# A change to a kernel

A Trainium2 kernel in raw Bass. Each change is traced through the code before it is run; then its result is given, and at the end why.

## The inputs

The reference program's inputs, by name, type and shape:

~~~text
L0_attn_a_x: float32 [1, 1024, 256]
L0_attn_a_norm_w: float32 [256]
L0_attn_a_wq: float32 [2048, 256]
L0_attn_a_wk: float32 [2048, 256]
L0_attn_a_wv: float32 [2048, 256]
L0_attn_a_wo: float32 [256, 2048]
L0_attn_a_qA: float32 [16, 256]
L0_attn_a_qB: float32 [2048, 16]
L0_attn_a_kA: float32 [16, 256]
L0_attn_a_kB: float32 [2048, 16]
L0_attn_a_vA: float32 [16, 256]
L0_attn_a_vB: float32 [2048, 16]
L0_attn_a_oA: float32 [16, 2048]
L0_attn_a_oB: float32 [256, 16]
L0_attn_b_Wq: float32 [256, 2048]
L0_attn_b_Wk: float32 [256, 512]
L0_attn_b_Wv: float32 [256, 512]
L0_attn_b_Wo: float32 [2048, 256]
L0_ffn_gate_w: float32 [16, 256]
L0_ffn_w_gate: float32 [16, 176, 256]
L0_ffn_w_up: float32 [16, 176, 256]
L0_ffn_w_down: float32 [16, 256, 176]
L0_ffn_sw_gate: float32 [352, 256]
L0_ffn_sw_up: float32 [352, 256]
L0_ffn_sw_down: float32 [256, 352]
~~~

## The kernel

This version passes the check below. Parts that the changes do not touch are left out, as marked.

~~~python
from contextlib import ExitStack
import numpy as np
import concourse.bass as bass
from concourse import mybir
F32 = mybir.dt.float32
F32R = mybir.dt.float32r
BF16 = mybir.dt.bfloat16
U32 = mybir.dt.uint32
ALU = mybir.AluOpType
ACT = mybir.ActivationFunctionType
AX = mybir.AxisListType
P = 128
# ... lines 13 to 30 left out
NG = 8
# ... lines 32 to 76 left out
def build(nc, d, out):
    ctx = ExitStack()
    with ctx:
        def sb(name, shape, dt=F32, c=ctx):
            return c.enter_context(nc.sbuf_tensor(name, shape, dt))
        sem = Sems(nc, ctx)
# ... lines 83 to 247 left out
                qt_lo = sb("qt_lo", [P, 2, HALF], F32R, over)
            raw = sb("raw", [P, 2, HALF], c=own)
# ... lines 250 to 258 left out
            vst = sb("vst", [P, 2, NT, 2 * DB], F32R, own)
            pb_low = sb("pb_low", [P, 6, P], c=own)
            pb_odd = sb("pb_odd", [P, 26, P], c=own)
            wvb = pb_odd[:, 0:8, :].rearrange("p (c a) k -> p c (a k)", c=NC)
            pt_hi = sb("pt_hi", [P, 3, HALF], F32R, own)
            pt_lo = sb("pt_lo", [P, 3, HALF], F32R, own)
            wsw_hi, wsw_lo = (pt_hi[:, n, :].rearrange("p (c a) -> p c a", c=NC) for n in range(2))
            o_low = sb("o_low", [DB, HALF], c=own)
            nmb = sb("nmb", [P, 2, NT], c=own)
            rsb = sb("rsb", [P, 2, NT], c=own)
            rib = sb("rib", [P, 2, NT], c=own)
            maskb = sb("maskb", [P, P], BF16, own)
            ot_b = sb("ot_b", [P, 2, HA, HALF], c=own)
            vb = ot_b[:, 0, :, :].rearrange("p (g k) (t d) -> p g k t d", k=2, d=DB)[:, :, 1, :, :]
        ot = {"a": ot_a, "b": ot_b}
        wo = {"a": wo_a, "b": wo_b}
        ot_hi = {"a": ot_hi_a, "b": ot_hi_b}
        ot_lo = {"a": ot_lo_a, "b": ot_lo_b}
        wos = {"a": wos_a, "b": wos_b}
        zbuf = nc.dram_tensor("zbuf", (NT * P, D), F32).ap()
        ybuf = nc.dram_tensor("ybuf", (NT * TILE_ROWS + NBP * P, D), F32).ap()
        def slot_of(s, n):
            return (n - N_SH + FIRST_SLOT[s]) % NE
        def slot(s, n):
            at = slot_of(s, n) * SLOT
            return w_ex[:, at:at + SLOT]
        def raw_tile(n):
            r = RAW_SLOT[n]
            if r < 2:
                return raw_w[:, r, :]
            return raw_x[:, r - 2, 0:XW]
        def pb(par, t):
            if t < 3:
                flat, at = pb_low[:, :, :].rearrange("p n k -> p (n k)"), (0, 1, 3)[t]
            elif t == 3:
                flat, at = yt[:, :, :].rearrange("p a n -> p (a n)"), 11
            elif par:
                flat, at = pb_odd[:, :, :].rearrange("p n k -> p (n k)"), (0, 5, 11, 18)[t - 4]
            elif t < 6:
                flat, at = yt[:, :, :].rearrange("p a n -> p (a n)"), (0, 5)[t - 4]
            else:
                flat, at = z[:, :, :].rearrange("p a n -> p (a n)"), (0, 7)[t - 6]
            return flat[:, P * at:P * (at + t + 1)]
        def after(engine, name, n):
            if not isinstance(n, int) or n > 0:
                engine.wait_ge(sem(name), n)
        def all_pairs(engine, head):
            for h in range(-3, 4):
                head(h // 2, h // 2 % 2, h % 2)
            with engine.Fori(1, HA // 4 - 1) as quad:
                for k in range(2):
                    for u in range(2):
                        head(2 * quad + k, k, u)
# ... lines 312 to 324 stand in the diff
            for n in range(NT // 2):
                sp.dma_start(x[:, 2 * n:2 * n + 2, :],
                             d["x"][2 * n:2 * n + 2].rearrange("t p d -> p t d")).then_inc(sem(f"x_loaded{n // 2}"), 16)
            sp.dma_start(idf[:, :], d["idf"]).then_inc(sem("ident_loaded"), 16)
            sp.dma_start(idb[:, :], d["idb"]).then_inc(sem("ident_loaded"), 16)
            sp.dma_start(norm_w[:, :], d["norm_w"]).then_inc(sem("ident_loaded"), 16)
            sp.dma_start(la[:, :, :], d["la"]).then_inc(sem("ident_loaded"), 16)
            def load_head(h, u, guard):
                if guard:
                    sp.wait_ge(sem("a_weff"), h - 1)
                sp.dma_start(lb[:, u, :], d["lb"][h]).then_inc(sem(f"wa_loaded{u}"), 16)
                sp.dma_start(wa[:, u, :, :, :], d["wa"][h]).then_inc(sem(f"wa_loaded{u}"), 16)
            load_head(0, 0, False)
            load_head(1, 1, False)
            sp.dma_start(rope[:, :, :], d["rope_a"]).then_inc(sem("a_consts"), 16)
            sp.dma_start(maska[:, :, :], d["maska"]).then_inc(sem("a_consts"), 16)
            with sp.Fori(1, HA // 2) as i:
                for u in range(2):
                    load_head(2 * i + u, u, True)
            def out_proj(s, w, lora):
                if s == "a":
                    sp.wait_ge(sem("a_weff"), HA)
                else:
                    sp.wait_ge(sem("b_rot"), 6 * NG)
                if lora:
                    sp.dma_start(ob[:, :], d["ob"]).then_inc(sem("a_consts"), 16)
                for h in range(HA):
                    u = h % WO_RING
                    if h >= WO_RING:
                        sp.wait_ge(sem(f"{s}_woe" if lora else f"{s}_wo_lo"), h - WO_RING + 1)
                    sp.dma_start(wo[s][:, u, :], d[w][h]).then_inc(sem(f"{s}_wo_loaded{u}"), 16)
                    if lora:
                        sp.dma_start(oa[:, u, :], d["oa"][h]).then_inc(sem(f"{s}_wo_loaded{u}"), 16)
            def ffn(s, before):
                def load(n):
                    r = RAW_SLOT[n]
                    if r in RAW_SLOT[:n]:
                        last = max(m for m in range(n) if RAW_SLOT[m] == r)
                        sp.wait_ge(sem(f"{s}_w_hi"), since(s, "w_hi") + high_parts(last))
                        if last < POOL_LO:
                            sp.wait_ge(sem(f"{s}_w_lo"), since(s, "w_lo") + 2 * (last + 1))
                        else:
                            sp.wait_ge(sem(f"{s}_w_lod"), since(s, "w_lod") + 2 * (last + 1 - POOL_LO))
                    elif r >= 2:
                        sp.wait_ge(sem(f"{s}_gu"), since(s, "gu") + 2 * NSH)
                        sp.wait_ge(sem(f"{s}_logits"), since(s, "logits") + 2)
                    if n < N_SH:
                        sp.dma_start(raw_w[:, n, 0:SH_PART], d["wsh"][n]).then_inc(sem(f"{s}_raw{n}"), 16)
                    else:
                        sp.dma_start(raw_tile(n), d["wx"][n - N_SH]).then_inc(sem(f"{s}_raw{r}"), 16)
                sp.wait_ge(sem(f"{before}_oacc"), HA)
                load(0)
                sp.dma_start(wg[:, :, :], d["wg"]).then_inc(sem(f"{s}_consts"), 16)
                sp.dma_start(ie[:, :], d["ie"]).then_inc(sem(f"{s}_consts"), 16)
                for n in range(1, OUT_SPLITS):
                    load(n)
                sp.wait_ge(sem(f"{before}_oacc"), 2 * HA)
                sp.dma_start(cf[:, :], d["cf"]).then_inc(sem(f"{s}_kc"), 16)
                sp.dma_start(cb[:, :], d["cb"]).then_inc(sem(f"{s}_kc"), 16)
                for n in range(OUT_SPLITS, N_W):
                    load(n)
            def gather_back(s):
                for u in range(YB_RING):
                    sp.wait_ge(sem(f"{s}_sca{u}"), since(s, f"sca{u}") + 16 * uses(u, YB_RING))
                tiles = ybuf[0:NT * TILE_ROWS, :].rearrange("(t r) e -> t r e", r=TILE_ROWS)
                for n in range(NT // 2):
                    sp.dma_start(yg[:, 2 * n:2 * n + 2, :],
                                 tiles[2 * n:2 * n + 2, 0:TOPK * P, :].rearrange("t (p k) e -> p t (k e)", k=TOPK)).then_inc(
                        sem(f"{s}_{BACK[n]}"), 16)
            out_proj("a", "wo_a", True)
            ffn("f", "a")
            sp.wait_ge(sem("f_down"), NSH + 39 + 1)
            sp.dma_start(wvb[:, :, :], d["wvb"]).then_inc(sem("b_wv_loaded"), 16)
            sp.dma_start(wsw[:, :, :], d["wsw"]).then_inc(sem("b_wv_loaded"), 16)
            sp.wait_ge(sem("f_w_lod"), 2 * (N_W - POOL_LO))
            sp.dma_start(wb[:, :, :], d["wb"][0]).then_inc(sem("wb_loaded"), 16)
            sp.wait_ge(sem("f_down"), NM)
            sp.dma_start(maskb[:, :], d["maskb"]).then_inc(sem("b_consts"), 16)
            gather_back("f")
            sp.dma_start(rope[:, :, :], d["rope_b"]).then_inc(sem("b_consts"), 16)
            def load_group(g):
                sp.wait_ge(sem("b_w_hi"), g)
                sp.wait_ge(sem("b_w_lo"), g)
# ... lines 408 to 413 stand in the diff
            def stack(n, piece, r):
                pair, at = piece // 2 - 1, slice(HALF * (piece % 2), HALF * (piece % 2) + HALF)
                sp.wait_ge(sem("b_lo"), n + 1)
                for part, src, dst, which in ((qt_hi, 0, 0, 0), (qt_lo, 0, 64, 0), (qt_lo, 64, 0, 1), (qt_hi, 64, 64, 1)):
                    sp.dma_start(qh[dst:dst + 64, pair, which, at].bitcast(F32),
                                 part[src:src + 64, r, :].bitcast(F32)).then_inc(
                        sem(f"b_stacked{piece}"), 16)
            def group(g, gp):
                if not (isinstance(g, int) and g == NG - 1):
                    n = 6 * (g + 1)
                    for piece in range(4):
                        swap(n + piece, piece % 2)
                    stack(n + 2, 2, 0)
                    stack(n + 3, 3, 1)
                    if not (isinstance(g, int) and g >= NG - 2):
                        load_group(g + 2)
                    swap(n + 4, 0)
                    swap(n + 5, 1)
                    stack(n + 4, 4, 0)
                    stack(n + 5, 5, 1)
            load_group(1)
            swap(4, 0)
            swap(5, 1)
            stack(4, 4, 0)
            stack(5, 5, 1)
            all_groups(sp, group)
            out_proj("b", "wo_b", False)
            ffn("g", "b")
            gather_back("g")
            for n in range(NT // 2):
                sp.wait_ge(sem("g_added"), since("g", "added") + 2 * n + 2)
                sp.dma_start(out[2 * n:2 * n + 2].rearrange("t p d -> p t d"),
                             x[:, 2 * n:2 * n + 2, :]).then_inc(sem("stored"), 16)
            sp.wait_ge(sem("stored"), 16 * (NT // 2))
        @block.vector
        def _(dve):
            v = nc.vector
            v.memset(xt_hi[:, :, 0:PAD].bitcast(F32), 0.0)
            v.memset(xt_hi[:, :, PAD + T:TP].bitcast(F32), 0.0)
            v.memset(xt_lo[:, :, 0:PAD].bitcast(F32), 0.0)
            v.memset(xt_lo[:, :, PAD + T:TP].bitcast(F32), 0.0)
            v.memset(kr[:, :, 0:PAD], 0.0)
            v.memset(pa[:, :, KW:2 * P], 0.0)
            v.memset(negh[:, :, :], -0.5).then_inc(sem("padded"), 1)
            def variance(s, half):
                me = sem(f"{s}_ln")
                for t in range(4 * half, 4 * half + 4):
                    dve.wait_ge(me, since(s, "ln") + 4 * half + t + 1)
                    v.bn_aggr(mv[:, t, :], stats[:, t, :]).then_inc(me, 1)
                dve.wait_ge(me, since(s, "ln") + 8 * half + 8)
                four = slice(4 * half, 4 * half + 4)
                ins = v.tensor_scalar(var[:, 0, four], mv[:, four, 1], LN_EPS, None, ALU.add)
                if s == "a":
                    ins.then_inc(sem("a_var_eps"), 1)
# ... lines 468 to 560 left out
            def head_a(i, ip, u):
                for kind, dh, n in steps_a(("weff", "rope", "max", "inv"), i, u):
                    h = 2 * i + u + dh
                    if kind == "weff":
                        if isinstance(h, int) and h < 2:
# ... lines 566 to 575 left out
                if isinstance(i, int) and 0 <= 2 * i + u < 4:
# ... lines 577 to 832 left out
                            elif t0 == 6:
                                norm_lo("b", 0, ACC["f"][1])
                    if s == "f" and t0 == 2:
                        mean_square("b", "f", 0)
                        variance("b", 0)
            ffn("f", "a")
            mean_square("b", "f", 1)
            variance("b", 1)
            dve.wait_ge(sem("b_consts"), 32)
            def cos_b(n, piece, r=None, bank=7):
                dve.wait_ge(sem("b_raw"), n + 1 - TURNED_BY_PE)
                after(dve, "b_lo", n - 1)
                half = piece % 2
                v.tensor_tensor(ra[:, half if r is None else r, :], ps[:, bank, :], rope[:, 0, HALF * half:HALF * half + HALF],
                                ALU.mult).then_inc(sem("b_cos"), 1)
            def low_b(n, kp, piece, r=None):
                dve.wait_ge(sem("b_hi"), n + 1)
                half = piece % 2
                r = half if r is None else r
                if piece < 2:
                    at = slice(HALF * half, HALF * half + HALF)
                    ins = v.tensor_tensor(kh[:, kp, 1, at], ra[:, r, :], kh[:, kp, 0, at].bitcast(F32),
                                          ALU.subtract)
                else:
                    ins = v.tensor_tensor(qt_lo[:, r, :], ra[:, r, :], qt_hi[:, r, :].bitcast(F32), ALU.subtract)
                ins.then_inc(sem("b_lo"), 1)
            def row_max_b(h, par, i):
                t = SCORE_TILES[i]
                dve.wait_ge(sem("b_scores"), NT * h + i + 1)
                b = 2 * (i % 2)
                v.tensor_reduce(nmb[:, par, i:i + 1],
                                ps[:, b:b + 2, :].rearrange("p b k -> p (b k)")[:, 0:P * (t + 1)],
                                AX.X, ALU.max, negate=True).then_inc(sem("b_max"), 1)
            def row_inv_b(h, par, i):
                dve.wait_ge(sem("b_exp"), NT * h + i + 1)
                after(dve, "b_pn", NT * h + i - 2 * NT + 1)
                v.reciprocal(rib[:, par, i - 1:i + 1], rsb[:, par, i - 1:i + 1]).then_inc(sem("b_inv"), 2)
            def pt_lo_b(h, s):
                c = CHB * h + s
                first, n = chunk_columns(s)
                dve.wait_ge(sem("b_pt_hi"), c + 1)
                after(dve, "b_prod", c - 2)
                at = slice(P * first, P * first + P * n)
                v.tensor_tensor(pt_lo[:, s % 3, at], ps[:, 4 + s % 2, at], pt_hi[:, s % 3, at].bitcast(F32),
                                ALU.subtract).then_inc(sem("b_pt_lo"), 1)
            def o_add(h, hh, g, bank):
                dve.wait_ge(sem("b_o_low"), 2 * h + bank - 6 + 1)
                half = 7 - bank
                r = 64 * (hh % 2)
                v.tensor_tensor(ot_b[r:r + 64, half, 2 * g + hh // 2, :],
                                ps[0:64, bank, :], o_low[:, :], ALU.add).then_inc(sem("b_ot"), 1)
            def head(g, gp, hh):
                for kind, dh, i in steps(("max", "inv", "pt_lo", "o_add", "cos", "low"), g, hh):
                    h = QPG * g + hh + dh
                    piece = 6 * (g + 1 + dh) + i
                    if kind == "max":
                        row_max_b(h, (hh + dh) % 2, i)
                    elif kind == "inv" and i % 2:
                        row_inv_b(h, (hh + dh) % 2, i)
                    elif kind == "pt_lo":
                        pt_lo_b(h, i)
                    elif kind == "o_add":
                        o_add(h, head_at(g, gp, hh, dh)[2], head_at(g, gp, hh, dh)[0], 6 + i)
                    elif kind == "cos":
                        if isinstance(piece, int) and piece == 6:
                            low_b(4, 0, FIRST_PIECES[4], 0)
                            low_b(5, 0, FIRST_PIECES[5], 1)
                        cos_b(piece, i)
                    elif kind == "low":
                        low_b(piece, (gp + 1 + dh) % 2, i)
            def group(g, gp):
                for hh in range(QPG):
                    head(g, gp, hh)
            def first_parts(n):
                dve.wait_ge(sem("b_proj"), n + 1)
                after(dve, "b_lo", n - 1)
                at = slice(HALF * (FIRST_PIECES[n] % 2), HALF * (FIRST_PIECES[n] % 2) + HALF)
                v.tensor_tensor(ra[:, n % 2, :], ps[:, FIRST_BANKS[n], :], rope[:, 0, at],
                                ALU.mult).then_inc(sem("b_cos"), 1)
                v.tensor_tensor(rb[:, n % 2, :], ps[:, FIRST_BANKS[n] + 1, :], rope[:, 1, at],
                                ALU.mult).then_inc(sem("b_sin"), 1)
            def first_low(n):
                piece = FIRST_PIECES[n]
                if piece < 2:
                    low_b(n, 0, piece, n % 2)
                    return
                dve.wait_ge(sem("b_hi"), n + 1)
                at = slice(HALF * (piece % 2), HALF * (piece % 2) + HALF)
                v.tensor_tensor(qh[DB:2 * DB, 0, 0, at], ra[0:DB, n % 2, :], qh[0:DB, 0, 0, at].bitcast(F32),
                                ALU.subtract)
                v.tensor_tensor(qh[0:DB, 0, 1, at], ra[DB:2 * DB, n % 2, :], qh[DB:2 * DB, 0, 1, at].bitcast(F32),
                                ALU.subtract).then_inc(sem("b_lo"), 1)
            first_parts(0)
            normalized("b", 1)
            first_parts(1)
            first_low(0)
            norm_lo("b", 1, ACC["f"][0])
            first_low(1)
            first_parts(2)
            first_parts(3)
            first_low(2)
            cos_b(4, FIRST_PIECES[4], 0, FIRST_BANKS[4])
            first_low(3)
            cos_b(5, FIRST_PIECES[5], 1, FIRST_BANKS[5])
            head(-1, 1, QPG - 2)
            head(-1, 1, QPG - 1)
            all_groups(dve, group)
            head(NG, 0, 0)
            head(NG, 0, 1)
            out_proj("b", "g")
            ffn("g", "b")
        @block.gpsimd
        def _(pool):
            g_ = nc.gpsimd
            def norm(s, half):
                parts = 2 if s == "a" else 1
                pool.wait_ge(sem(f"{s}_var"), since(s, "var") + half + 1)
                four = slice(4 * half, 4 * half + 4)
                g_.tensor_tensor(rstd[:, 0:parts, four], var[:, 0:parts, four], negh[:, 0:parts, four],
                                 ALU.pow).then_inc(sem(f"{s}_rstd"), 1)
            pool.wait_ge(sem("padded"), 1)
            norm("a", 0)
            norm("a", 1)
            def w_lo(h, u):
# ... lines 957 to 967 left out
            def lb_low(h, u):
                pool.wait_ge(sem("a_lr_hi"), h)
                if isinstance(h, int) and h == 2:
# ... lines 971 to 1002 left out
            def head_a(i, ip, u):
                for kind, dh, n in steps_a(("w_lo", "lb_lo", "rotate", "norm"), i, u):
                    h = 2 * i + u + dh
                    if kind == "lb_lo":
                        if isinstance(h, int) and h > HA:
# ... lines 1008 to 1013 left out
                        elif not (isinstance(h, int) and (h < 2 or h == HA)):
                            if isinstance(h, int) and h == 2:
# ... lines 1016 to 1082 left out
            def rot_b(n, piece, r=None):
# ... lines 1084 to 1086 left out
                pool.wait_ge(sem(f"b_swapped{r}"),
                             64 * (n // 2 + 1) - before if isinstance(n, int) else 32 * n + 64 - 32 * half - before)
# ... lines 1089 to 1092 left out
                g_.tensor_tensor(ra[:, r, :], ra[:, r, :], rb[:, r, :], ALU.add).then_inc(sem("b_rot"), 1)
            def v_lo_b(g, gp):
                pool.wait_ge(sem("b_v_hi"), g + 1)
                g_.tensor_tensor(vst[:, gp, :, DB:2 * DB], vb[:, g, :, :],
                                 vst[:, gp, :, 0:DB].bitcast(F32), ALU.subtract).then_inc(sem("b_v_lo"), 1)
# ... lines 1098 to 1102 left out
            def head(g, gp, hh):
                for kind, dh, i in steps(("norm", "rotate"), g, hh):
# ... lines 1105 to 1108 left out
                    if hh == QPG - 1 and kind == "norm" and not (isinstance(g, int) and not -1 <= g < NG - 1):
                        if i == V_SPLIT_AT:
                            v_lo_b(g + 1, 1 - gp)
                        if i == W_LO_AT and not (isinstance(g, int) and g >= NG - 2):
                            w_lo_b(g + 2)
            def group(g, gp):
                for hh in range(QPG):
                    head(g, gp, hh)
# ... lines 1117 to 1123 left out
                g_.tensor_tensor(ra[:, n % 2, :], ra[:, n % 2, :], rb[:, n % 2, :], ALU.add).then_inc(sem("b_rot"), 1)
            for n in range(TURNED_BY_PE, 6):
                rot_b(n, FIRST_PIECES[n], n % 2)
            head(-1, 1, QPG - 2)
            head(-1, 1, QPG - 1)
            all_groups(pool, group)
            head(NG, 0, 0)
            head(NG, 0, 1)
            ffn("g")
        @block.scalar
        def _(act):
# ... lines 1135 to 1202 left out
            def head_a(i, ip, u):
                if isinstance(i, int) and 2 * i + u == HA:
# ... lines 1205 to 1207 left out
                for kind, dh, n in steps_a(("w_hi", "lb_hi", "v_out", "exp", "pt", "o_out"), i, u):
                    h = 2 * i + u + dh
                    if kind == "w_hi":
                        if not (isinstance(h, int) and h == 0):
                            w_hi(h, i + (u + dh) // 2, (u + dh) % 2)
                    elif kind == "lb_hi":
                        if isinstance(h, int) and h > HA:
# ... lines 1215 to 1217 left out
                        elif not (isinstance(h, int) and (h < 2 or h == HA)):
# ... lines 1219 to 1307 left out
                    s_.copy(ht_hi[:, m % 2, :, :].rearrange("p c t -> p (c t)"), ps[:, 2, 0:2 * P]).then_inc(
                        sem(f"{s}_h_hi"), 1)
                def y_out(b):
                    act.wait_ge(sem(f"{s}_down"), since(s, "down") + NSH + b + 1)
                    u = b % YB_RING
                    if b >= YB_RING:
                        act.wait_ge(sem(f"{s}_sca{u}"), since(s, f"sca{u}") + 16 * (b // YB_RING))
                    s_.copy(yb[:, u, :], ps[:, ACC[before][0] + b % 2, 0:D]).then_inc(sem(f"{s}_ye"), 1)
                shared_silu(0)
                shared_hi(0)
                shared_silu(1)
                norm(s, 1, ACC[before][1])
                keep_z(s, 1)
                shared_hi(1)
                expert_hi(s, 5)
                shared_silu(2)
                shared_hi(2)
                shared_silu(3)
                expert_hi(s, POOL_LO, 0)
                shared_silu(4)
                expert_hi(s, POOL_LO, 1)
                shared_hi(3)
                shared_hi(4)
                shared_silu(5)
                x_hi(0)
                shared_hi(5)
                silu(NSH)
                x_hi(1)
                for n, part in ACT_HI.get(NSH - 1, ()):
                    expert_hi(s, n, part)
                for j in range(NSH, NM):
                    if j + 2 < NM:
                        x_hi(j + 2 - NSH)
                    if j + 1 < NM:
                        silu(j + 1)
                    h_hi(j)
                    if j > NSH:
                        y_out(j - 1 - NSH)
                    for n, part in ACT_HI.get(j, ()):
                        expert_hi(s, n, part)
                    if s == "f":
                        if j == NM - 4:
                            act.wait_ge(sem("b_wv_loaded"), 32)
                            s_.copy(wvb_hi[:, :, :], wvb[:, :, :]).then_inc(sem("b_wv_hi"), 1)
                        elif j == NM - 3:
                            w_hi_b(0)
                        elif j == NM - 2:
                            act.wait_ge(sem("b_wv_loaded"), 32)
                            s_.copy(wsw_hi, wsw[:, :, :]).then_inc(sem("b_wv_hi"), 1)
                y_out(NB - 1)
                act.wait_ge(sem(f"{s}_idx"), since(s, "idx") + 4)
                s_.activation(ex[:, :, :], ex[:, :, :], ACT.Exp).then_inc(sem(f"{s}_ex"), 1)
            ffn("f", "a")
# ... lines 1361 to 1369 stand in the diff
                half = piece % 2
                r = half if r is None else r
                at = slice(HALF * half, HALF * half + HALF)
                if piece < 2:
                    after(act, "b_scores", 32 * g - 32)
                    ins = s_.copy(kh[:, kp, 0, at], ra[:, r, :])
                else:
                    pair = piece // 2 - 1
                    after(act, "b_scores", 32 * g - 16 + 16 * pair)
                    ins = s_.copy(qt_hi[:, r, :], ra[:, r, :])
                ins.then_inc(sem("b_hi"), 1)
            def v_hi_b(g, gp):
                if isinstance(g, int) and g == 0:
                    act.wait_ge(sem("b_vout"), NT)
                s_.copy(vst[:, gp, :, 0:DB], vb[:, g, :, :]).then_inc(sem("b_v_hi"), 1)
            def exp_b(h, par, i):
                st = NT * h + i
                t = SCORE_TILES[i]
                act.wait_ge(sem("b_max"), st + 1)
                after(act, "b_inv", st - 2 * NT + 1)
                after(act, "b_turned", CHB * (h - 2) + 8 if t >= 4 else CHB * (h - 1) + 9 + t)
                b = 2 * (i % 2)
                s_.activation(pb(par, t), ps[:, b:b + 2, :].rearrange("p b k -> p (b k)")[:, 0:P * (t + 1)],
                              ACT.Exp, bias=nmb[:, par, i:i + 1],
                              accum_out=rsb[:, par, i:i + 1]).then_inc(sem("b_exp"), 1)
            def pt_hi_b(h, s):
                c = CHB * h + s
                first, n = chunk_columns(s)
                at = slice(P * first, P * first + P * n)
                act.wait_ge(sem("b_turned"), c + 1)
                after(act, "b_prod", c - 2)
                s_.copy(pt_hi[:, s % 3, at], ps[:, 4 + s % 2, at]).then_inc(sem("b_pt_hi"), 1)
            def o_low_b(h, bank):
                act.wait_ge(sem("b_prod"), CHB * h + (8 if bank == 6 else CHB))
                after(act, "b_ot", 2 * h + bank - 6)
                s_.copy(o_low[:, :], ps[64:128, bank, :]).then_inc(sem("b_o_low"), 1)
            def head(g, gp, hh):
                for kind, dh, i in steps(("exp", "pt_hi", "o_low", "raw", "high"), g, hh):
                    h = QPG * g + hh + dh
                    piece = 6 * (g + 1 + dh) + i
                    if kind == "exp":
                        exp_b(h, (hh + dh) % 2, i)
                    elif kind == "pt_hi":
                        pt_hi_b(h, i)
                    elif kind == "o_low":
                        o_low_b(h, 6 + i)
                    elif kind == "raw":
                        raw_b(piece, g + 1 + dh, i)
                        if i == 5 and not (isinstance(g, int) and g + 1 + dh >= NG - 1):
                            w_hi_b(g + 2 + dh)
                    elif kind == "high":
                        high_b(piece, g + 1 + dh, (gp + 1 + dh) % 2, i)
                    if hh == QPG - 1 and not (isinstance(g, int) and not -1 <= g < NG - 1):
                        if (kind, i) == ("exp", V_SPLIT_AT - 1):
                            v_hi_b(g + 1, 1 - gp)
                    if isinstance(g, int) and (g, hh, kind) == (-1, QPG - 1, "exp") and i < 2:
                        v_out_b((4 + 2 * i, 5 + 2 * i))
            def group(g, gp):
                for hh in range(QPG):
                    head(g, gp, hh)
            def v_out_b(tiles):
                for t in tiles:
                    act.wait_ge(sem("b_v"), t + 1)
                    s_.copy(vb[:, :, t, :],
                            ps[:, VALUE_BANKS[t], :].rearrange("p (g d) -> p g d", g=NG)).then_inc(sem("b_vout"), 1)
            def first_raw(n):
                raw_b(n, 0, n, FIRST_BANKS[n])
            def first_high(n):
                piece = FIRST_PIECES[n]
                if piece in (2, 3):
                    act.wait_ge(sem("b_rot"), n + 1)
                    at = slice(HALF * (piece % 2), HALF * (piece % 2) + HALF)
                    s_.copy(qh[0:DB, 0, 0, at], ra[0:DB, n % 2, :])
                    s_.copy(qh[DB:2 * DB, 0, 1, at], ra[DB:2 * DB, n % 2, :]).then_inc(sem("b_hi"), 1)
                else:
                    high_b(n, 0, 0, piece, n % 2)
            norm("b", 0, ACC["f"][1])
            first_high(0)
            norm("b", 1, ACC["f"][0])
            first_high(1)
            v_out_b((0, 1))
            first_high(2)
            first_raw(4)
            first_high(3)
            first_raw(5)
            v_out_b((2, 3))
            w_hi_b(1)
            head(-1, 1, QPG - 2)
            head(-1, 1, QPG - 1)
            first_high(4)
            first_high(5)
            all_groups(act, group)
            head(NG, 0, 0)
            head(NG, 0, 1)
            out_proj("b", "g")
            ffn("g", "b")
        @block.tensor
        def _(pe):
            t_ = nc.tensor
            def mm(o, l, r, start=True, stop=True):
                return t_.matmul(o, l, r, start=start, stop=stop)
            def norm(s, half, bank):
                for q in range(2 * half, 2 * half + 2):
                    for m in range(4):
                        t = 4 * (q // 2) + m
                        pe.wait_ge(sem(f"{s}_z"), since(s, "z") + t + 1)
                        last = t_.transpose(ps[:, bank + q % 2, P * m:P * m + P], z[:, t, P * (q % 2):P * (q % 2) + P],
                                            idf[:, :])
                    last.then_inc(sem(f"{s}_zt"), 1)
            def three(o, lhs, rhs, first=True, last=True):
                terms = [(lhs(c, a), rhs(c, b)) for c in range(NC) for a, b in ((0, 0), (0, 1), (1, 0))]
                for n, (l, r) in enumerate(terms):
                    ins = mm(o, l, r, start=first and n == 0, stop=last and n == len(terms) - 1)
                return ins
            def xt(part, c, a, n):
                return (xt_hi, xt_lo)[part][:, c, PAD + a:PAD + a + n]
            pe.wait_ge(sem("ident_loaded"), 64)
            def first_lora(h, bank):
                pe.wait_ge(sem(f"wa_loaded{h}"), 32)
                for c in range(NC):
                    last = mm(ps[:, bank + c, 0:3 * P], la[0:3 * RANK, c, :], lb[0:3 * RANK, h, :])
                last.then_inc(sem("a_lora"), 1)
            first_lora(0, 4)
            norm("a", 0, 0)
            norm("a", 1, 2)
            first_lora(1, 6)
            def lora(h, i, u):
                pe.wait_ge(sem("a_lr_lo"), h)
                after(pe, "a_mul", 4 * h - 4)
                if u == 0:
                    after(pe, "a_vout", 5 * i)
                for c in range(NC):
                    mm(ps[:, c, 0:3 * P], la_s[:, c, :], lb_hi[:, u, :], True, False)
                    last = mm(ps[:, c, 0:3 * P], la_s[:, c, :], lb_lo[:, u, :], False, True)
                last.then_inc(sem("a_lora"), 1)
            def qk(h, u, piece):
                if piece == 0:
                    pe.wait_ge(sem("a_w_lo"), h + 1)
                if piece >= 2:
                    pe.wait_ge(sem("a_mul"), 4 * h + piece - 1)
                elif isinstance(h, int) and h == 0:
                    pe.wait_ge(sem("a_xt_lo"), 2 * piece + 2)
                elif not (isinstance(h, int) and h == HA - 1):
                    pe.wait_ge(sem("a_weff"), h + 2)
                else:
                    pe.wait_ge(sem("a_vout"), 5 * (HA // 2))
                w = piece // 2
# ... lines 1517 to 1546 left out
            def turn_a(h, n):
                pe.wait_ge(sem("a_pn"), 4 * h + n + 1)
                after(pe, "a_pt", 4 * h + n - 1)
                if isinstance(h, int) and h == 0 and n == 0:
# ... lines 1551 to 1569 left out
            def head_a(i, ip, u):
                if isinstance(i, int) and 2 * i + u == HA - 1:
# ... lines 1572 to 1575 left out
                for kind, dh, n in steps_a(("lora", "qk", "values", "scores", "turn", "products"), i, u):
                    h = 2 * i + u + dh
                    if kind == "lora":
                        if not (isinstance(h, int) and h < 2):
# ... lines 1580 to 1772 left out
            def values_b(tiles):
                for t in tiles:
                    for earlier in range(t):
                        if VALUE_BANKS[earlier] == VALUE_BANKS[t]:
                            pe.wait_ge(sem("b_vout"), earlier + 1)
                    three(ps[:, VALUE_BANKS[t], :], lambda c, a: xt(a, c, P * t, P),
                          lambda c, b: (wvb_hi, wvb_lo)[b][:, c, :]).then_inc(sem("b_v"), 1)
            def first_proj(n):
                piece = FIRST_PIECES[n]
                for earlier in range(n):
                    if FIRST_BANKS[earlier] == FIRST_BANKS[n]:
                        pe.wait_ge(sem("b_sin"), earlier + 1)
# ... lines 1785 to 1803 left out
            def scores(h, g, kp, hh, i):
# ... lines 1805 to 1807 left out
                if i == 0:
                    pe.wait_ge(sem("b_lo"), 6 * g + (4 if hh < 2 else 6))
                    for piece in (2, 3) if hh < 2 else (4, 5):
                        after(pe, f"b_stacked{piece}", 64 * g if hh < 2 else 64 * (g + 1))
# ... lines 1812 to 1820 left out
            def turn(h, par, s):
                after(pe, "b_pt_lo", CHB * h + s - 1)
                if isinstance(h, int) and h == 0 and s == 0:
# ... lines 1824 to 1835 left out
            def products(h, g, gp, hh, s):
# ... lines 1837 to 1848 left out
                at = slice(P * first, P * first + P * n)
                mm(ps[:, bank, at], vst[:, gp, block, :], pt_hi[:, s % 3, at], block == 0, False)
                mm(ps[:, bank, at], vst[:, gp, block, :], pt_lo[:, s % 3, at], False,
                   s in (7, 11)).then_inc(sem("b_prod"), 1)
            def head(g, gp, hh):
                for kind, dh, i in steps(("scores", "turn", "products", "proj"), g, hh):
                    h = QPG * g + hh + dh
                    if kind == "scores":
                        scores(h, *head_at(g, gp, hh, dh), i)
                        if isinstance(g, int) and (g, hh) == (-1, QPG - 1) and i in (1, 2):
                            values_b((2 + 2 * i, 3 + 2 * i))
                    elif kind == "turn":
                        turn(h, (hh + dh) % 2, i)
                    elif kind == "products":
                        products(h, *head_at(g, gp, hh, dh), i)
                    elif kind == "proj":
                        after(pe, "b_ot", 2 * (QPG * g + heads_before(hh, i)))
                        proj(6 * (g + 1 + dh) + i, g + 1 + dh, i)
            def group(g, gp):
                for hh in range(QPG):
                    head(g, gp, hh)
            pe.wait_ge(sem("b_w_lo"), 1)
            pe.wait_ge(sem("b_wv_lo"), 1)
            pe.wait_ge(sem("b_xt_lo"), 2)
            first_proj(0)
            first_proj(1)
            norm("b", 1, ACC["f"][0])
            values_b((0, 1))
            pe.wait_ge(sem("b_xt_lo"), 4)
            for n in range(2, 6):
                first_proj(n)
            values_b((2, 3))
            head(-1, 1, QPG - 2)
            head(-1, 1, QPG - 1)
            all_groups(pe, group)
            head(NG, 0, 0)
            head(NG, 0, 1)
            out_proj("b", "g")
            ffn("g", "b")
SCORE_TILES = [7, 6, 5, 4, 0, 1, 2, 3]
DUE = {
    "scores": [-10647, -9100, -8439, -7549, -4710, -4010, -3635, -2475],
    "max": [-5876, -4239, -3700, -2534, -503, 1321, 1994, 3613],
    "exp": [-9990, -9451, -7729, -5706, -5063, -4221, -3626, -3073],
    "inv": [-3513, -3512, 158, 159, 2001, 2002, 4819, 4820],
    "norm": [-8499, -8337, -7596, -6868, -6241, -1170, -1050, -322],
    "turn": [-1346, -895, -369, 1231, 1393, 2198, 3421, 4557, 5591, 6229, 6973, 7353],
    "pt_hi": [-3268, -2448, -798, 259, 1408, 1622, 3041, 4318, 4661, 5595, 5827, 6041],
    "pt_lo": [3651, 4305, 5646, 5967, 6740, 6802, 7803, 10136, 10431, 11671, 12899, 13375],
    "products": [1099, 1356, 2116, 3368, 5369, 5582, 5632, 6309, 7245, 7880, 8423, 9075],
    "o_low": [6053, 6881],
    "o_add": [13528, 13726],
    "proj": [2962, 5984, 12664, 20628, 30385, 32448],
# ... lines 1902 to 1909 stand in the diff
    found = []
    for kind in kinds:
        piece = kind in PIECES
        for n, due in enumerate(DUE[kind]):
            if piece:
                behind, at = divmod(due - 10000 * hh, 10000 * QPG)
                if at >= 10000:
                    continue
                exists = not isinstance(g, int) or 0 <= g + behind * -1 < NG - 1
            else:
                behind, at = divmod(due, 10000)
                exists = not isinstance(g, int) or 0 <= QPG * g + hh - behind < QPG * NG
            if exists:
                found.append((at, kind, -behind, n))
    return [step[1:] for step in sorted(found)]
DUE_A = {
    "scores": [-2814, -2697, 374, 3456],
    "max": [-5526, -2751, -703, 2846],
    "exp": [-3466, -584, -433, 2074],
    "inv": [-3918, -2077, 933, 3313],
    "norm": [-1286, 252, 5740, 8099],
    "turn": [3024, 3161, 3794, 7608],
    "pt": [1207, 1472, 2634, 7879],
    "products": [3717, 5961, 10934, 11408],
    "qk": [-11595, -10158, -8812, -6881],
    "rope": [-12107, -11071, -10381, -8168],
    "rotate": [-10532, -8716, -2282, -2146],
    "o_out": [6909, 10401],
    "lora": [-23336],
    "weff": [-26505],
    "lb_hi": [-38200],
    "lb_lo": [-31600],
    "w_hi": [-22148],
    "w_lo": [-20996],
    "values": [-5947, -5197, -5193, -4867, -4660],
    "v_out": [-6442, -5984, -5916, -4629, -3917],
}
PAIRED = ("values", "v_out")
FACTORS = ("lb_hi", "lb_lo")
def steps_a(kinds, i, u):
    found = []
    for kind in kinds:
        for n, due in enumerate(DUE_A[kind]):
            if kind in PAIRED:
                behind, at = divmod(due - 10000 * u, 20000)
                if at >= 10000:
                    continue
                exists = not isinstance(i, int) or 0 <= i - behind < HA // 2
            else:
                behind, at = divmod(due, 10000)
                exists = not isinstance(i, int) or 0 <= 2 * i + u - behind < (HA + 4 if kind in FACTORS else HA)
            if exists:
                found.append((at, kind, -behind, n))
    return [step[1:] for step in sorted(found)]
def head_at(g, gp, hh, dh):
    dg, hh = divmod(hh + dh, QPG)
    return g + dg, (gp + dg) % 2, hh
def pieces_before(g, hh):
    done = sum(due < 10000 * hh + DUE["products"][8] for due in DUE["proj"])
    return 6 * g + 6 + (0 if isinstance(g, int) and g == NG - 1 else done)
# ... lines 1970 to 1975 left out
OT_ALL = {"a": 2 * HA, "b": 2 * QPG * NG}
# ... lines 1977 to 1992 left out
FIRST_PIECES = (0, 2, 1, 3, 4, 5)
# ... lines 1994 to 2021 left out
def kernel(**inputs):
# ... lines 2023 to 2080 left out
    wq = a["attn_b_Wq"].reshape(NC, P, NG, QPG * DB)
    wk = a["attn_b_Wk"].reshape(NC, P, NG, DB)
# ... lines 2083 to 2085 left out
    m["wvb"] = a["attn_b_Wv"].reshape(NC, P, NG * DB).transpose(1, 0, 2)
# ... lines 2087 to 2096 left out
~~~

## The check

Each version is built for the chip and then run in the instruction-level simulator with its race detector on. The run must end, and the outputs must be finite and agree with the reference within bounds. A version can fail by a data race, a semaphore race, a deadlock, NaN or inf, wrong values, a read of memory that it has not written, or a refusal by the build. The simulator fills memory that was never written with NaN and refuses most reads of bytes that still belong to an earlier tile. The race detector takes semaphore waits and drains, with what follows from them, as order. Queue order serves between TensorE's matmuls and transposes, except in the row-tile case below; on another engine it does not order a compute instruction's write after an earlier compute instruction's read, whatever the distance. It also counts as data races, when nothing orders them, two engines on one PSUM bank and 32-partition quadrant, reads included; two matmuls from different row tiles of one tiling mode into one bank and quadrant; and two Pool instructions in which different Q7 cores both read or both write the same 16 partitions, the cores being counted from each operand's start partition. A wait on an engine's compute instruction covers its earlier compute instructions. Most reads of SBUF or PSUM bytes last written under another tensor's name are refused, padding included.

## Change 1, to the kernel above

~~~diff
--- before.py
+++ after.py
@@ -312,13 +312,8 @@
             for h in range(HA - 4, HA + 3):
                 head(h // 2, h // 2 % 2, h % 2)
         def all_groups(engine, group):
-            group(0, 0)
-            group(1, 1)
-            with engine.Fori(1, NG // 2 - 1) as i:
-                for gp in range(2):
-                    group(2 * i + gp, gp)
-            group(NG - 2, 0)
-            group(NG - 1, 1)
+            for g in range(NG):
+                group(g, g % 2)
         block = ctx.enter_context(nc.Block())
         @block.sync
         def _(sp):
@@ -408,6 +403,9 @@
                 sp.dma_start(wb[:, :, :], d["wb"][g]).then_inc(sem("wb_loaded"), 16)
             def swap(n, r):
                 sp.wait_ge(sem("b_raw"), n + 1 - TURNED_BY_PE)
+                earlier = (n - 2) % 6
+                if earlier >= 2 and n >= 6:
+                    sp.wait_ge(sem(f"b_stacked{earlier}"), 64 * (n // 6))
                 for src, dst in ((32, 0), (0, 32), (96, 64), (64, 96)):
                     sp.dma_start(rb[dst:dst + 32, r, :], raw[src:src + 32, r, :]).then_inc(
                         sem(f"b_swapped{r}"), 16)
@@ -1361,9 +1359,6 @@
             def raw_b(n, g, piece, bank=7):
                 act.wait_ge(sem("b_proj"), n + 1)
                 after(act, "b_rot", n - 1)
-                earlier = (piece - 2) % 6
-                if earlier >= 2 and not (isinstance(n, int) and n < 6):
-                    act.wait_ge(sem(f"b_stacked{earlier}"), 64 * g)
                 s_.copy(raw[:, piece % 2, :], ps[:, bank, :]).then_inc(sem("b_raw"), 1)
             def high_b(n, g, kp, piece, r=None):
                 act.wait_ge(sem("b_rot"), n + 1)
@@ -1902,8 +1897,8 @@
     "raw": [3565, 5512, 12941, 18784, 29512, 32525],
     "cos": [9132, 11581, 20032, 25295, 35830, 38334],
     "rotate": [3935, 7296, 14785, 20377, 30609, 34693],
-    "high": [10304, 11959, 20292, 22604, 40401, 41876],
-    "low": [17629, 24257, 26441, 28306, 45983, 46970],
+    "high": [10304, 11959, 20292, 24300, 40401, 41876],
+    "low": [17900, 24257, 26441, 28306, 45983, 47900],
 }
 PIECES = ("proj", "raw", "cos", "rotate", "high", "low")
 def steps(kinds, g, hh):
~~~

### Trace

1. Hunks, in order.
 - `all_groups`: the `Fori` over middle groups becomes `for g in range(NG)`. It touches the g, gp and n arguments of all five engines.
 - `swap` (SP queue): gains a wait on `b_stacked{earlier}` at `64 * (n // 6)` for n >= 6, before the DMAs raw → rb.
 - `raw_b` (ScalarE): loses the wait on `b_stacked{earlier}` at `64 * g`, before writing raw.
 - DUE: `high[3]` 22604 → 24300 (ScalarE), `low[0]` 17629 → 17900 and `low[5]` 46970 → 47900 (VectorE).

2. Unrolling. Before, groups 0, 1, 6 and 7 were ints and 2..5 were `2*i+gp` with parity gp. Now g % 2 gives the same parity. Int guards such as `g >= NG - 2`, `g == NG - 1` and `not -1 <= g < NG - 1` are all false for g = 2..5, as in the loop. `steps` tests `0 <= g - behind < NG - 1`, true for g = 2..5 with behind 0 or 1. The Pool wait is `64*(n//2+1)` for an int against `32n+64-32*half`, each less `before`: without `before`, n = 14 gives 512 and 512, n = 15 gives 512 and 512. Same values. `n >= 6` in `swap` needs an int n, which the unrolled groups, `swap(4, 0)` and `swap(5, 1)` all supply.

3. What did the removed wait guard? Raw is read only by the swap DMAs, and `after(act, "b_rot", n - 1)` stays; rotation n-2 waited for the swap of n-2, so overwriting raw[n%2] remains ordered. The stack DMAs read `qt_hi[r]` and `qt_lo[r]`, which `high_b` and `low_b` rewrite. That is the hazard the wait covered.

4. Is qt_hi still guarded? Piece 2 of group G (n = 6G+2) writes qt_hi[0], last read by stack of piece 4 of group G-1. New chain: SP at swap(6G) waits `b_stacked4 >= 64G`; later SP issues swap(6G+2); Pool waits `b_swapped0`; Pool increments `b_rot`; `high_b` waits `b_rot >= n+1`. G = 1: piece 4 was stacked once, 64, equal to the wait. G = 4: four times, 256. G = 7: 448. Piece 3 is the same through piece 5 and swap(6G+1). Piece 4 (earlier = 2): pieces 2 and 3 of group 0 are written straight into qh by `first_high`, so after group G `b_stacked2` is 64G; the wait is 64G. Piece 5 is alike. `low_b` follows through `b_hi`. The chain is made only of waits and completions, so it closes.

5. Can a different increment meet the new waits? `b_stacked4` rises beyond 64G only by a stack that SP issues after this wait. The count is then exact, all four DMAs at 16 each being required. The Trainium skill's DMA page says only the full count means landed data; 64G is the full count. PE's waits on the same semaphores remain before the next increments, since `high_b` keeps `after(act, "b_scores", ...)`.

6. Does the new SP wait hang? SP order per group: swap 0..3, stack 2, stack 3, load, swap 4, swap 5, stack 4, stack 5. Each awaited stack is issued earlier on SP and has no later prerequisite. For n = 6, stack(4) and stack(5) wait for `low_b(4)` and `low_b(5)`, which VectorE runs before `cos_b(6)`; that cos needs raw_b(6), now free of the stack wait. No cycle.

7. `high[3]` moves in hh 2 from 2604 to 4300, past pt_hi 6 (3041) and exp 3 of the next head (4294). low 3 (VectorE, 8306) now needs both. Exp 3 needs max 3 (VectorE 7466), before 8306. pt_hi 6 needs turn 6, which needs pt_lo 4 (6740), also before. Its `b_prod` wait needs product 3, fed by pt_lo 3 (5967). Neither needs low 3. The first PE user is scores 0 of the next group at 9353, reached after turn 6. `high[2]` at 292 still comes first, so `b_hi` counts keep their meaning.

8. `low[5]` moves in hh 0 from 6970 to 7900, past max 3 (7466) and pt_lo 6 (7803). SP's stack 5 waits for low 5, and the next swap 0 and Pool's rotate 0 (3935) sit behind it. Does max 3 or pt_lo 6 need that rotate? Max 3 needs scores 3 (PE 2451). pt_lo 6 needs pt_hi 6 on ScalarE (3041), ahead of raw 0 (3565), and turn 6 (PE 3421), ahead of proj 1 (5984). The norms of the current head ran in the preceding window. PE's proj 0 (2962) waits on `b_ot`, supplied by o_add at 3528 and 3726. Exp 2 before pt_hi 6 needs max 2 (6300). None needs rotate 0. `cos_b` for piece 1 of the next group (51581) needs low 5: 47900 precedes it. Scores of hh 2 at 49353 also come later.

9. `low[0]` moves in hh 1 from 7629 to 7900, past pt_lo 6 (7803). pt_hi 6 there follows raw 2 (2941), which needs rotate 0, not low 0. Piece 2's cos (20032) waits `b_lo >= 6G+1`, and 17900 is before it. ra[0] is thus read before being rewritten. Does moving low 5 or low 0 drop an order that max 3 or pt_lo 6 relied on? `row_max_b` waits `b_scores`, earlier `row_inv_b` waited the old exps, and `pt_lo_b` waits `b_pt_hi` and `b_prod` itself. No.

10. Late users of the stacks: group 7's pieces are awaited by PE in `scores` at 448 or 512, independent of the removed ScalarE wait. Left-out lines of `proj`, `turn`, `scores` and `rot_b` are not altered and not guessed at.

11. Weighing: the riskiest access is the `qt_hi[:, r, :]` write against the stack DMA's read. It is closed by `sp.wait_ge(sem(f"b_stacked{earlier}"), 64 * (n // 6))` followed by `b_swapped` and `b_rot`. The reordered steps show no cycle. The forecast is a pass, with residual risk in a hidden wait making a cycle with the three moved steps.

Verdict before the run: it passes the check (chance of passing: 88 in 100).

### Result

The version failed with a data race.

~~~text
RaceCondition: Single-core race (core 0)
WRITE(qt_lo) without proper synchronization with prior op WRITE(raw) which is Activation instruction #664, but this WRITE is only synchronized with Activation instructions through #663.
Prior Instruction I-9679 : ACT TensorCopy wait:S[b_rot]>=5 out=[dt.float32@raw_set:[[1024, 128], [1, 512]]] in=[dt.float32@ps_set+3584:[[4096, 128], [1, 512]]]  update:S[b_raw]++1
Current Instruction I-2695 : DVE TensorTensor wait:S[b_hi]>=5 out=[dt.float32r@qt_lo_set:[[1024, 128], [1, 512]]] in=[dt.float32@ra_set:[[1024, 128], [1, 512]], dt.float32@qt_hi_set:[[1024, 128], [1, 512]]] op=AluOpType.subtract  update:S[b_lo]++1
~~~

## Trying a fix

The current instruction is VectorE's `low_b(4)` (`b_hi` >= 5), writing `qt_lo[:, 0, :]`. The prior one is ScalarE's `raw_b(6)` (`b_rot` >= 5, bank 7), writing `raw[:, 0, :]`. The message treats both names as the same bytes: `qt_lo` comes from `over`, `raw` from `own`, likely reusing the closed stack's space. Step 3 overlooked that. Rotation 4 admits both writers; the removed `b_stacked4` >= 64 wait had put `raw_b(6)` after `low_b(4)` and stack 4's reads. The new wait in `swap` comes after `b_raw`, hence after the overwrite. A repair that leaves `raw` on these bytes must order the `raw` write itself behind the stack, for pieces 0, 1, 4 and 5 alike, and the wait can go back into `raw_b`; pieces 2 and 3 follow on ScalarE.

~~~diff
--- before.py
+++ after.py
@@ -1360,4 +1360,7 @@
                 act.wait_ge(sem("b_proj"), n + 1)
                 after(act, "b_rot", n - 1)
+                earlier = (piece - 2) % 6
+                if earlier >= 2 and n >= 6:
+                    act.wait_ge(sem(f"b_stacked{earlier}"), 64 * g)
                 s_.copy(raw[:, piece % 2, :], ps[:, bank, :]).then_inc(sem("b_raw"), 1)
             def high_b(n, g, kp, piece, r=None):
~~~

The full stack count follows `low_b` and the DMA reads, so both hazards on the shared bytes close. Counts match the earlier kernel; unrolling makes `n` an int. The new risk is a cycle with the moved steps: raw 1 (5512) now needs low 5 (7900), behind max 3 and pt_lo 6. Those need ScalarE only up to pt_hi 6 (3041), and exp 4 (4937) already waits for max 4 (9497). Hidden waits in `proj` leave a small doubt. Chance of passing: 90 in 100.

The patched version passed the check.

The pass confirms that the restored wait orders the `raw` write behind `low_b` and the stack's reads, and that it makes no cycle with the moved due times; the patched version was not run on a chip. It cures the fault and gives up the removal of ScalarE's wait. The wait added in `swap` is now needless, since `swap` waits `b_raw`; no run tested the patched version without it. Separate space for `raw`, if there is room for it, would be another place to mend; the allocations that would tell are partly left out, and no run tested it.

## Why change 1 failed

The rule is the check's: two writes to the same bytes from different engines race unless waits or drains order them, whatever names the bytes carry. Before the change, ScalarE's wait for the full stack count protected them; the message confirms the sharing.

A chip would be harmed too: if raw lands first, the subtract overwrites it before the swap, which now waits for the stack; if it lands between subtract and stack, qt_lo is lost.

The trace in hindsight. Step 3 went wrong: "Raw is read only by the swap DMAs", so "overwriting raw[n%2] remains ordered". It assumed that a buffer's name covers all users of its bytes. Step 4 then guarded only the later `high_b` and `low_b` writes, and never asked what `raw_b` itself overwrites.

The print gave two signs. `qt_lo` is allocated with `over` at a deeper indentation, directly before `raw` with `own` and the same shape. And the removed wait makes a write of `raw` wait for a DMA that reads only `qt_hi` and `qt_lo`, with piece and piece - 2 on the same half; that wait is explained at once if `raw` lies on a stack source.

Step 6 noted that the raw step is "now free of the stack wait" but used this only against a deadlock. Step 11's choice of the riskiest access falls with step 3. The failure does not concern the due times of steps 7 to 9: the patched version keeps them and passes.

To carry over. When a wait before a write is removed, or moved to a later consumer, ask why that write waited on that semaphore, and check whether the written tensor shares bytes with another tensor, for instance one allocated in a context that has closed.
